# A change to a kernel

A Trainium2 kernel in raw Bass. Each change is traced through the code before it is run; then its result is given, and at the end why.

## The inputs

The reference program's inputs, by name, type and shape:

~~~text
x: float32 [32, 128, 512]
itok_B_0_7: int32 [32]
itok_B_0_8: int32 [32]
condB_tauraws: float32 [32]
cond_256: float32 [32, 128]
condB_bn2: float32 [32]
cond_1024: float32 [32, 512]
condB_zX: float32 [32]
condB_zY: float32 [32]
condB_zR: float32 [32]
L0_cond_weight: float32 [8, 512, 512]
L0_cond_bias: float32 [8, 512]
L1_cond_W1: float32 [10, 512, 128]
L1_cond_b1: float32 [10, 128]
L1_cond_W2: float32 [10, 128, 512]
L1_cond_b2: float32 [10, 512]
L1_cond_gamma: float32 [10, 512]
L1_cond_beta: float32 [10, 512]
L2_cond_tau_ctx: float32 []
L2_cond_Wg: float32 [512, 1024]
L2_cond_bg: float32 [512]
L2_cond_Wn1: float32 [128, 512]
L2_cond_bn1: float32 [128]
L2_cond_Wsoma: float32 [512, 512]
L2_cond_bsoma: float32 [512]
L2_cond_Wtemp: float32 [512, 512]
L2_cond_btemp: float32 [512]
L2_cond_Wout: float32 [512, 512]
L2_cond_gamma: float32 [512]
L2_cond_beta: float32 [512]
~~~

## The kernel

This version passes the check below. Parts that the changes do not touch are left out, as marked.

~~~python
import concourse.bass as bass
from concourse import mybir
from contextlib import ExitStack
def cond_resid_kernel(nc, x, xt, subject, language, tau, wn2, bn2, blend, zx, zy, zr, l0_w, l0_b,
                      l1_w1, l1_b1, l1_w2, l1_b2, l1_gamma, l1_beta, tau_ctx, wg, cols, wn1,
                      wsoma, wtemp, wout, l2_gamma, l2_beta, out):
    f32, f32r, bf16, i32 = mybir.dt.float32, mybir.dt.float32r, mybir.dt.bfloat16, mybir.dt.int32
    ALU, ACT, AX = mybir.AluOpType, mybir.ActivationFunctionType, mybir.AxisListType
    P = 128
    NB, T, C = x.shape
    NP = NB // 2
    NS = l0_w.shape[0]
    NL, _, H1 = l1_w1.shape
    D = tau.shape[0]
    HN = wn1.shape[1]
    CC = C // P
    W2 = 2 * T
    Q = 8
    NK = T // Q
    KG = P // D
    NG = NK // KG
    QUAD = 32
# ... lines 23 to 27 left out
    with ExitStack() as ctx:
        def sb(name, shape, dt=f32):
            return ctx.enter_context(nc.sbuf_tensor(name, shape, dt))
        def sem(name):
            return ctx.enter_context(nc.semaphore(name))
        wg_r = sb("wg_r", [P, 2, 2 * CC, C], f32r)
        wsoma_r = sb("wsoma_r", [P, 2, CC, C], f32r)
        wn1_r = sb("wn1_r", [P, 2, CC, HN], f32r)
# ... lines 36 to 38 left out
        vj = sb("vj", [P, Q, C], f32r)
        w0_land = sb("w0_land", [P, CC // 2, C])
        w0_r = sb("w0_r", [P, 2, CC, C], f32r)
# ... lines 42 to 61 stand in the diff
        spread = sb("spread", [P, KG, Q])
        blend_n = sb("blend_n", [P, C])
        ctx_decay = sb("ctx_decay", [P, 2, T])
# ... lines 65 to 68 left out
        cols_t = sb("cols_t", [P, 3 * CC + 1])
        bg_c, bsoma_c, btemp_c, bn1_c = (cols_t[:, 0:CC], cols_t[:, CC:2 * CC], cols_t[:, 2 * CC:3 * CC],
                                         cols_t[:, 3 * CC:3 * CC + 1])
# ... lines 72 to 77 stand in the diff
        for name, width in (("u", NG * C), ("acc", CC * W2), ("soma", CC * W2), ("prod", 2 * C), ("nb", C), ("x3", C),
                            ("mix", 2 * P), ("mixt", P), ("mixi", P), ("h1T", W2), ("m", W2),
                            ("tg", 2 * W2), ("mn", 2 * D), ("small", 64), ("x2b", 4 * C),
# ... lines 81 to 103 left out
        xs = buf("xs").rearrange("p (r c) -> p r c", r=2)
        xT = buf("xT").rearrange("p (a t) -> p a t", a=CC)
        actT = buf("actT").rearrange("p (a t) -> p a t", a=CC)
        hT = buf("actT")[:, 0:T]
# ... lines 108 to 112 left out
        xh = sb("xh", [P, 2, CC, T], f32r)
# ... lines 114 to 121 left out
        def scratch(width, dt=f32):
            v = work[:, prep[0]:prep[0] + width]
            prep[0] += width
            assert prep[0] <= plan["small"][0]
# ... lines 126 to 148 stand in the diff
        h1T_ps, mt_ps = B_MOD[:, 0:W2], B_MOD[:, W2:2 * W2]
        mn_ps = B_MOD[:, 0:W2].rearrange("p (r t) -> p r t", r=2)
        hT_ps = B_A1[:, 0:T]
        RING = bank[4:6]
        G_ROWS = bank[6:8]
        STATES = ((bank[4], bank[5], bank[6], bank[4]), (bank[5], bank[4], bank[7], bank[5]))
        SPREADS = bank[6:8]
        ident_ready = sem("ident_ready")
        raw_loaded = [sem(f"raw_loaded_{n}") for n in ("wg_ctx", "wg_x", "wsoma", "wtemp", "wout")]
        hi_made = sem("hi_made")
# ... lines 159 to 169 stand in the diff
        achain = sem("act_step_done")
        expo_ready = sem("expo_ready")
        raw_decay = sem("raw_decay")
        blend_turned = sem("blend_turned")
        blend_soft = sem("blend_soft")
        blend_back = sem("blend_back")
# ... lines 176 to 189 stand in the diff
            h1_done h1_ready mod_done mt_ready m_ready msh_ready ms_ready mn_turned mn_ready
            z2_done z2_summed wg_done tg_ready gT_ready g_turned ghi_ready glo_ready
# ... lines 192 to 195 left out
        S = {n: sem(n) for n in names}
        def live(p):
# ... lines 198 to 208 stand in the diff
            ADDS[n + 1] = ADDS[n] + (len(W_TILES[n // 2]) if n >= 2 else 0)
# ... lines 210 to 212 left out
        def _(sp):
# ... lines 214 to 220 stand in the diff
                    return bass.ds(sp.value_load(ids_sb[0:1, 0, b:b + 1], min_val=0, max_val=NS - 1), 1)
                def language_of(b):
                    return bass.ds(sp.value_load(ids_sb[0:1, 1, b:b + 1], min_val=0, max_val=NL - 1), 1)
                def load_w0(p, r, half):
# ... lines 225 to 228 left out
                    blocks = slice(half * P * CC // 2, (half + 1) * P * CC // 2)
# ... lines 230 to 236 left out
                def load_x(p, r):
                    b = 2 * p + r
                    if past(p, 1):
                        sp.wait_ge(S["x2b_ready"], b - 1)
                        sp.wait_ge(S["x2T_turned"], b - 1)
                    sp.dma_start(xs[:, r], x[b:b + 1].rearrange("a t c -> (a t) c")).then_inc(S[f"x_loaded_{r}"], 16)
                def load_w1(p, r):
                    b = 2 * p + r
# ... lines 245 to 250 stand in the diff
                        sp.wait_ge(S["l1_done"], b)
                    sp.dma_start(w2_t[:, :], l1_w2[language_of(b)].rearrange("l h c -> (l h) c")).then_inc(S["w2_loaded"], 16)
# ... lines 253 to 262 left out
                def store(p, r):
                    b = 2 * p + r
                    sp.wait_ge(S["fin_ready"], b + 1)
# ... lines 266 to 286 stand in the diff
                        load_xT(i + 3, 0)
# ... lines 288 to 292 left out
        def _(pool):
            g_ = nc.gpsimd
# ... lines 295 to 315 left out
            def mask_spread():
                pool.wait_ge(raw_decay, 2)
                g_.affine_select(out=spread[:, :, :], in_=spread[:, :, :], compare_op=ALU.is_ge, fill=0.0, base=0,
                                 pattern=[[-D, KG], [0, Q]], channel_multiplier=1).then_inc(pool_done, 1)
                pool.wait_ge(pool_done, n_done + 1)
# ... lines 321 to 347 stand in the diff
                at_ = 0
                for k_, j in enumerate(W_TILES[w]):
                    width = NK * (Q - j)
                    dst = acc_q[:, 2 * half:2 * half + 2, :, NK * j:T]
                    src = prod[:, n % 2, at_:at_ + 4 * width].rearrange("p (a r t) -> p a r t", a=2, r=2)
                    before = ADDS[n] + k_
# ... lines 354 to 380 left out
                g_.tensor_copy(zb[:, r], zt[:, b:b + 1, :].rearrange("p a z -> p (a z)")).then_inc(S["zb_set"], 1)
# ... lines 382 to 386 left out
                g_.tensor_tensor(mixt, neigh[:, :], zb[:, r, 1:2].to_broadcast([P, P]), ALU.mult).then_inc(S["mix_set"], 1)
                g_.tensor_tensor(mixi, ident[:, :], zb[:, r, 0:1].to_broadcast([P, P]), ALU.mult).then_inc(S["mix_set"], 1)
                pool.wait_ge(S["mix_set"], 3 * b + 2)
                g_.tensor_tensor(mix[:, r], mixt, mixi, ALU.add).then_inc(S["mix_set"], 1)
            def neighbours(p, r):
# ... lines 392 to 394 left out
                    pool.wait_ge(S["out_stored"], 16 * b)
# ... lines 396 to 418 stand in the diff
                    row_factors(i, 1)
                    mix_rows(i, 1)
                    rstd(mv_c, rs_c, 2, i, 0)
                    neighbours(i, 0)
                if i == -2:
# ... lines 424 to 430 stand in the diff
# ... lines 431 to 448 left out
# ... lines 449 to 458 stand in the diff
                    act.dma_start(dst, src).then_inc(const_loaded, 16)
                one(cols_t[:, :], cols)
                one(bl_raw[0:D, :], blend)
# ... lines 462 to 464 left out
                for dst, src in ((lnat[:, D:D + 1], tau), (bn2_c[:, :], bn2)):
                    one(dst, src.partition_broadcast(KG).rearrange("k (d a) -> k d a", a=1))
# ... lines 467 to 474 stand in the diff
                for a in range(CC):
                    a_.activation(parts[:, 0, a], raw[:, n % 2, a], ACT.Copy, scale=factor).then_inc(hi_made, 1)
            def w0_hi(p, r, half):
                b = 2 * p + r
                act.wait_ge(S["w0_loaded"], 32 * b + 16 * half + 16)
                if 2 * p + r:
                    act.wait_ge(S["l0_done"], b)
                a_.activation(w0_r[:, 0, half * CC // 2:(half + 1) * CC // 2], w0_land[:, :, :], ACT.Copy).then_inc(S["w0hi_ready"], 1)
            def x_hi(p, r):
                b = 2 * p + r
                act.wait_ge(S["xT_loaded"], 16 * (b + 1))
                if 2 * p + r:
                    act.wait_ge(S["l0_done"], b)
                a_.activation(xh[:, 0], xT, ACT.Copy).then_inc(S["xhi_ready"], 1)
            def x1_turned(p, r):
                b = 2 * p + r
                act.wait_ge(S["x1T_turned"], b + 1)
                if 2 * p + r:
                    act.wait_ge(S["l1_done"], b)
                a_.activation(actT, B_A1[:, :].rearrange("p (a t) -> p a t", a=CC), ACT.Copy).then_inc(S["x1T_ready"], 1)
# ... lines 495 to 501 stand in the diff
                if past(p, 1) and r == 0:
                    act.wait_ge(S["soma_done"], CC * p)
                a_.activation(x2h[:, 0, :, r * T:(r + 1) * T], B_A1[:, :].rearrange("p (a t) -> p a t", a=CC), ACT.Copy).then_inc(S["x2hi_ready"], 1)
# ... lines 505 to 512 left out
            def mod_hidden(p):
                act.wait_ge(S["h1_done"], p + 1)
                a_.activation(h1T, h1T_ps, ACT.Gelu, bias=bn1_c).then_inc(S["h1_ready"], 1)
# ... lines 516 to 552 left out
            def tn_copy(p, r):
                b = 2 * p + r
                act.wait_ge(S["spread_done"], NG * (b + 1))
                if r == 0:
                    act.wait_ge(S["acc_ready"], N_ADD * (p + 1))
                a_.activation(tn[:, r], SPREADS[r][:, :], ACT.Copy).then_inc(S["tn_ready"], 1)
            def t_hi(p, r):
                b = 2 * p + r
                act.wait_ge(S["temp_ready"], b + 1)
                if r == 0 and past(p, 1):
                    act.wait_ge(S["out_done"], b)
                a_.activation(th[:, 0, :, r], temp_q[:, r], ACT.Copy).then_inc(S["thi_ready"], 1)
# ... lines 565 to 587 left out
            def exps():
# ... lines 589 to 594 left out
                a_.activation(alpha_ctx, lnat[:, D + 1:D + 2], ACT.Exp).then_inc(achain, 1)
            def mod_weights():
                act.wait_ge(wn1_loaded, 16)
# ... lines 598 to 629 stand in the diff
# ... lines 630 to 634 left out
                if live(i + 1):
# ... lines 636 to 638 left out
# ... lines 639 to 664 stand in the diff
                if live(i + 1):
                    soma_gelu(i + 1, 2)
                    soma_gelu(i + 1, 3)
# ... lines 668 to 677 stand in the diff
# ... lines 678 to 686 left out
# ... lines 687 to 693 stand in the diff
                done[0] += 1
                dve.wait_ge(dchain, done[0])
            def lo_parts(n):
                _, parts, factor = MATRICES[n]
                for a in range(CC):
                    dve.wait_ge(hi_made, CC * n + a + 1)
                    v_.scalar_tensor_tensor(parts[:, 1, a], raw[:, n % 2, a], factor, parts[:, 0, a].bitcast(f32),
                                            ALU.mult, ALU.subtract).then_inc(lo_made, 1)
            def w0_lo(p, r, half):
                b = 2 * p + r
# ... lines 704 to 730 stand in the diff
                link(v_.tensor_copy(zt[:, :, 1], zraw[:, 1]))
# ... lines 732 to 737 stand in the diff
                link(v_.tensor_scalar(btemp_c, btemp_c, 0.5, None, ALU.mult))
                link(v_.tensor_scalar(e_k[:, 1:2], e_p, NK - 1, None, ALU.bitwise_and))
                link(v_.tensor_copy(k_f, e_k[:, 1:2]))
# ... lines 741 to 748 left out
                link(v_.tensor_scalar(keep, decay[:, :, :], 0.0, None, ALU.is_ge))
                link(v_.tensor_scalar(decay[:, :, :], decay[:, :, :], 0.0, None, ALU.max))
                link(v_.tensor_tensor(decay[:, :, :], decay[:, :, :],
# ... lines 752 to 762 stand in the diff
                for r in range(KG):
                    v_.tensor_tensor(bl_rep[:, :, r], bl_t, bl_m.unsqueeze(2).to_broadcast([P, CC, D]), ALU.mult).then_inc(blend_soft, 1)
            def decays():
# ... lines 766 to 768 left out
                link(v_.tensor_tensor(decay[:, :, :], decay[:, :, :], keep, ALU.mult))
# ... lines 770 to 794 stand in the diff
                v_.bn_stats(st_a, xs[:, r]).then_inc(S["st1_ready"], 1)
# ... lines 796 to 838 left out
                v_.scalar_tensor_tensor(g_a, tg[:, a % 2], 1.0, g_a, ALU.add, ALU.mult).then_inc(S["gT_ready"], 1)
# ... lines 840 to 848 left out
            def state_weights_lo(p, r):
                dve.wait_ge(S["amathi_ready"], 2 * p + r + 1)
                v_.tensor_tensor(amath[:, 1], amat, amath[:, 0].bitcast(f32), ALU.subtract).then_inc(S["amatlo_ready"], 1)
            def g_lo(p, r):
# ... lines 853 to 860 stand in the diff
                    dve.wait_ge(S["acc_ready"], N_ADD * p + ADDS[n - 1])
                at_ = 0
                for j in W_TILES[w]:
                    width = NK * (Q - j)
                    src = RING[n % 2][:, at_:at_ + 4 * width].rearrange("p (a r t) -> p a r t", a=2, r=2)
                    if n < 2:
                        dst = acc_q[:, 2 * half:2 * half + 2]
                    else:
                        dst = prod[:, n % 2, at_:at_ + 4 * width].rearrange("p (a r t) -> p a r t", a=2, r=2)
                    ins = v_.tensor_tensor(dst, src, g_q[:, 2 * half:2 * half + 2, :, 0:width], ALU.mult)
# ... lines 871 to 878 left out
            def temporal(p, r):
                b = 2 * p + r
                dve.wait_ge(S["tn_turned"], b + 1)
                if r == 0:
                    dve.wait_ge(S["acc_ready"], N_ADD * (p + 1))
                v_.tensor_tensor(temp_q[:, r].rearrange("p a (q k) -> p a q k", q=Q),
                                 B_C[:, :].rearrange("p (a k q) -> p a q k", a=CC, q=Q),
                                 acc_q[:, :, r].rearrange("p a (q k) -> p a q k", q=Q), ALU.add).then_inc(S["temp_ready"], 1)
# ... lines 887 to 915 left out
            def final_sum(p, r):
# ... lines 917 to 920 left out
                v_.scalar_tensor_tensor(nb, nb, zb[:, r, 2:3], B_C[:, :], ALU.mult, ALU.add).then_inc(S["lap_ready"], 1)
            def final(p, r):
                b = 2 * p + r
# ... lines 924 to 959 stand in the diff
# ... lines 960 to 986 left out
                if live(i + 1):
# ... lines 988 to 1002 stand in the diff
# ... lines 1003 to 1016 left out
                if live(i + 1):
# ... lines 1018 to 1027 stand in the diff
                if live(i + 1):
                    chunk_terms(i + 1, 3)
                if live(i + 2):
# ... lines 1031 to 1042 stand in the diff
                    chunk_terms(i + 1, 5)
# ... lines 1044 to 1056 left out
                if live(i + 1):
# ... lines 1058 to 1064 left out
                    blend_state(i + 1, 1, 0)
# ... lines 1066 to 1071 stand in the diff
        def _(pe):
            mm = nc.tensor.matmul
            def turn(dst, src):
                for a in range(CC):
                    ins = nc.tensor.transpose(dst[:, a * P:(a + 1) * P], src[:, a * P:(a + 1) * P], ident[:, :])
                return ins
            def rows_times(dst, act, weight, blocks, start, stop):
                for a in blocks:
                    for x_part, w_part in ((0, 0), (0, 1), (1, 0)):
                        ins = mm(dst, act[:, x_part, a], weight[:, w_part, a],
                                 start=(start and a == 0 and x_part + w_part == 0), stop=(stop and a == CC - 1 and x_part == 1))
                return ins
            def cols_times(dst, weight, act, first_block, o, onto=False):
                for a in range(CC):
                    for w_part, x_part in ((0, 0), (0, 1), (1, 0)):
                        ins = mm(dst, weight[:, w_part, first_block + a, o * P:(o + 1) * P], act[:, x_part, a],
# ... lines 1088 to 1091 left out
            def l0(p, r, blocks):
                b = 2 * p + r
                if blocks[0] == 0:
# ... lines 1095 to 1107 stand in the diff
                b = 2 * p + r
                pe.wait_ge(S["x1_ready"], b + 1)
                if r:
                    pe.wait_ge(S["x1T_ready"], b)
                elif past(p, 1):
                    pe.wait_ge(S["x2T_ready"], b)
# ... lines 1114 to 1132 stand in the diff
                if r:
# ... lines 1134 to 1137 left out
            def mod_hidden(p):
                pe.wait_ge(S["x2hi_ready"], 2 * p + 2)
                pe.wait_ge(S["x2lo_ready"], 2 * p + 2)
                if past(p, 1):
                    pe.wait_ge(S["mn_ready"], p)
                cols_times(h1T_ps, wn1_r, x2h, 0, 0).then_inc(S["h1_done"], 1)
# ... lines 1144 to 1239 left out
            def blend_rows():
                pe.wait_ge(blend_soft, KG)
                for a in range(CC):
                    ins = nc.tensor.transpose(bank[7][:, a * P:(a + 1) * P], bl_rep[:, a].rearrange("p r d -> p (r d)"), ident[:, :])
                ins.then_inc(blend_back, 1)
            FRONT, BACK = (0, 1), (2, 3)
            for i in STEPS:
                if live(i + 2):
                    l0(i + 2, 0, FRONT)
                    l0(i + 2, 0, BACK)
# ... lines 1250 to 1259 stand in the diff
                    tn_turn(i, 1)
# ... lines 1261 to 1285 stand in the diff
                    laplacian(i, 0)
# ... lines 1287 to 1290 left out
                if live(i + 1):
                    gate_x(i + 1, 2)
# ... lines 1293 to 1303 stand in the diff
# ... lines 1304 to 1326 left out
                if live(i + 1):
                    state(i + 1, 0, 0)
# ... lines 1329 to 1334 stand in the diff
                    state(i + 1, 1, 2)
# ... lines 1336 to 1363 left out
    shape = arrays["in_x"].shape
# ... lines 1365 to 1368 left out
~~~

## The check

Each version is built for the chip and then run in the instruction-level simulator with its race detector on. The run must end, and the outputs must be finite and agree with the reference within bounds. A version can fail by a data race, a semaphore race, a deadlock, NaN or inf, wrong values, a read of memory that it has not written, or a refusal by the build. The simulator fills memory that was never written with NaN and refuses most reads of bytes that still belong to an earlier tile. The race detector takes semaphore waits and drains, with what follows from them, as order. Queue order serves between TensorE's matmuls and transposes, except in the row-tile case below; on another engine it does not order a compute instruction's write after an earlier compute instruction's read, whatever the distance. It also counts as data races, when nothing orders them, two engines on one PSUM bank and 32-partition quadrant, reads included; two matmuls from different row tiles of one tiling mode into one bank and quadrant; and two Pool instructions in which different Q7 cores both read or both write the same 16 partitions, the cores being counted from each operand's start partition. A wait on an engine's compute instruction covers its earlier compute instructions. Most reads of SBUF or PSUM bytes last written under another tensor's name are refused, padding included.

## Change 1, to the kernel above

~~~diff
--- before.py
+++ after.py
@@ -42,20 +42,8 @@
         w1_t = sb("w1_t", [P, CC, H1])
         w2_t = sb("w2_t", [P, C])
         gamma_t = sb("gamma_t", [P, C])
-        PART_ROW = (0, 2 * QUAD, 3 * QUAD)
-        TB = {}
-        n_table = 0
-        for name, width in (("b0", C), ("b2", C), ("b1", H1)):
-            TB[name] = (n_table, width)
-            n_table += width
-        tables = sb("tables", [P, n_table], bf16)
-        def table(name):
-            o, w = TB[name]
-            return tables[:, o:o + w]
-        subj_hot = sb("subj_hot", [P, NB], bf16)
-        lang_hot = sb("lang_hot", [P, NB], bf16)
-        subj_rows = sb("subj_rows", [P, 2, T], bf16)
-        lang_rows = sb("lang_rows", [P, 2, T], bf16)
+        b0_t = sb("b0_t", [P, C])
+        b1_t = sb("b1_t", [P, 2])
         ident = sb("ident", [P, P])
         neigh = sb("neigh", [P, P])
         decay = sb("decay", [P, NK, D])
@@ -72,6 +60,7 @@
         bn2_c = sb("bn2_c", [P, 1])
         lo_rows = sb("lo_rows", [P, 1])
         scal = sb("scal", [P, 2])
+        b2_t = b0_t
         ids_sb = sb("ids_sb", [1, 2, NB], i32)
         n_work = 0
         plan = {}
@@ -126,23 +115,19 @@
             return v.bitcast(dt) if dt is not f32 else v
         raw = scratch(2 * CC * C).rearrange("p (s a c) -> p s a c", s=2, a=CC)
         early = scratch(2 * C)
-        table_raw = scratch(n_table)
         lnat, lnat2 = scratch(D + 2), scratch(D + 2)
         zraw = scratch(3 * NB).rearrange("p (z b) -> p z b", z=3)
-        idr = scratch(2 * NB, i32).rearrange("p (z b) -> p z b", z=2)
-        idf = scratch(2 * NB).rearrange("p (z b) -> p z b", z=2)
         wn1_raw, wn2_raw = scratch(CC * HN).rearrange("p (a h) -> p a h", a=CC), scratch(D)
         e_decay = early[:, 0:C].bitcast(i32).rearrange("p (k d) -> p k d", k=NK)
         keep = early[:, 0:C].rearrange("p (k d) -> p k d", k=NK)
         bl_raw = early[:, C:2 * C]
-        vtmp = early.rearrange("p (s c) -> p s c", s=2)
         e_spread = scratch(Q * KG, i32).rearrange("p (k q) -> p k q", q=Q)
         e_spread_f = scratch(Q * KG).rearrange("p (k q) -> p k q", q=Q)
         e_j, e_p, e_k = scratch(Q, i32), scratch(1, i32), scratch(2, i32)
         e_j_f, p_f, k_f, t_f, alpha_j, alpha_ctx = scratch(Q), scratch(1), scratch(1), scratch(1), scratch(Q), scratch(1)
         bl_m = scratch(CC)
         bl_t = scratch(CC * D).rearrange("p (a d) -> p a d", a=CC)
-        bl_rep = table_raw[:, 0:CC * KG * D].rearrange("p (a r d) -> p a r d", a=CC, r=KG)
+        bl_rep = scratch(CC * KG * D).rearrange("p (a r d) -> p a r d", a=CC, r=KG)
         bank = [ctx.enter_context(nc.psum_tensor(f"bank{i}", [P, C], f32)) for i in range(8)]
         B_A2, B_A1, B_MOD, B_C = bank[0:4]
         GATES = bank[4:8]
@@ -159,11 +144,10 @@
         lo_made = sem("lo_made")
         wn1_loaded = sem("wn1_loaded")
         wn_made = sem("wn_made")
+        wn_lo_made = sem("wn_lo_made")
         const_loaded = sem("const_loaded")
         const2_loaded = sem("const2_loaded")
         ids_loaded = sem("ids_loaded")
-        rows_zeroed = sem("rows_zeroed")
-        rows_loaded = sem("rows_loaded")
         iota_ready = sem("iota_ready")
         pool_done = sem("pool_done")
         dchain = sem("dve_step_done")
@@ -176,14 +160,11 @@
         blend_shift = sem("blend_shift")
         blend_exp = sem("blend_exp")
         blend_copied = sem("blend_copied")
-        vj_full = sem("vj_full")
         vj_hi = sem("vj_hi")
         vj_lo = sem("vj_lo")
-        tables_ready = sem("tables_ready")
-        hot_ready = sem("hot_ready")
         zt_ready = sem("zt_ready")
         names = """x_loaded_0 x_loaded_1 xT_loaded w0_loaded w1_loaded w2_loaded gamma_loaded beta_loaded out_stored
-            subj_set lang_set zb_set mix_set
+            b0_loaded b1_loaded b2_loaded xb0_ready xb2_ready zb_set mix_set
             xhi_ready xlo_ready w0hi_ready w0lo_ready l0_done x1_ready x1T_turned x1T_ready h_done h_ready
             l1_done y_ready st1_ready mv1_ready ve1_ready rs1_ready t1_ready xb_ready x2_ready
             x2T_turned x2hi_ready x2lo_ready x2T_ready x2b_ready
@@ -198,11 +179,11 @@
             return 0 <= p < NP
         def past(p, n):
             return p >= n
-        STEPS = range(-4, NP + 2)
+        STEPS = range(-3, NP + 2)
         MATRICES = [(wg[C:2 * C], wg_r[:, :, CC:2 * CC], 1.0), (wg[0:C], wg_r[:, :, 0:CC], 1.0),
                     (wsoma, wsoma_r, 1.0), (wtemp, wtemp_r, 1.0), (wout, wout_r, 0.5)]
         N_CONST = 9
-        N_CONST2 = 5
+        N_CONST2 = 3
         N_POOL = 4 + 4 + 2
         ADDS = [0] * (NT + 1)
         for n in range(NT):
@@ -214,7 +195,7 @@
             with nc.allow_non_contiguous_dma(reason="small constant rows and columns"):
                 sp.dma_start(ids_sb[0:1, 0, :], subject.rearrange("(a b) -> a b", a=1)).then_inc(ids_loaded, 16)
                 sp.dma_start(ids_sb[0:1, 1, :], language.rearrange("(a b) -> a b", a=1)).then_inc(ids_loaded, 16)
-                for dst, src in ((idr[:, 0], subject), (idr[:, 1], language), (zraw[:, 0], zx), (zraw[:, 1], zy), (zraw[:, 2], zr)):
+                for dst, src in ((zraw[:, 0], zx), (zraw[:, 1], zy), (zraw[:, 2], zr)):
                     sp.dma_start(dst, src.partition_broadcast(P)).then_inc(const2_loaded, 16)
                 sp.wait_ge(ids_loaded, 2 * 16)
                 def subject_of(b):
@@ -245,6 +226,20 @@
                     if b:
                         sp.wait_ge(S["h_done"], b)
                     sp.dma_start(w1_t[:, :, :], l1_w1[language_of(b)].rearrange("l (a p) h -> p (l a) h", p=P)).then_inc(S["w1_loaded"], 16)
+                def load_b0(p, r):
+                    b = 2 * p + r
+                    if b:
+                        sp.wait_ge(S["y_ready"], b)
+                    sp.dma_start(b0_t[:, :], l0_b[subject_of(b)].rearrange("l c -> (l c)").partition_broadcast(P)).then_inc(S["b0_loaded"], 16)
+                def load_b1(p, r):
+                    b = 2 * p + r
+                    if b:
+                        sp.wait_ge(S["h_ready"], b)
+                    sp.dma_start(b1_t[:, r:r + 1], l1_b1[language_of(b)].rearrange("l (h a) -> (l h) a", a=1)).then_inc(S["b1_loaded"], 16)
+                def load_b2(p, r):
+                    b = 2 * p + r
+                    sp.wait_ge(S["xb0_ready"], b + 1)
+                    sp.dma_start(b2_t[:, :], l1_b2[language_of(b)].rearrange("l c -> (l c)").partition_broadcast(P)).then_inc(S["b2_loaded"], 16)
                 def load_w2(p, r):
                     b = 2 * p + r
                     if b:
@@ -266,21 +261,27 @@
                     sp.dma_start(out[b:b + 1].rearrange("a t c -> (a t) c"), fin).then_inc(S["out_stored"], 16)
                 for i in STEPS:
                     if live(i + 2):
+                        load_b0(i + 2, 0)
                         load_x(i + 2, 0)
+                        load_b1(i + 2, 0)
                         load_w1(i + 2, 0)
                         load_w2(i + 2, 0)
                         load_gamma(i + 2, 0)
+                        load_b2(i + 2, 0)
                         load_beta(i + 2, 0)
                         load_w0(i + 2, 1, 0)
                         load_xT(i + 2, 1)
+                        load_b0(i + 2, 1)
                         load_x(i + 2, 1)
                     if live(i - 1):
                         store(i - 1, 1)
                     if live(i + 2):
                         load_w0(i + 2, 1, 1)
+                        load_b1(i + 2, 1)
                         load_w1(i + 2, 1)
                         load_w2(i + 2, 1)
                         load_gamma(i + 2, 1)
+                        load_b2(i + 2, 1)
                         load_beta(i + 2, 1)
                     if live(i + 3):
                         load_w0(i + 3, 0, 0)
@@ -321,27 +322,22 @@
                 g_.affine_select(out=spread[:, :, :], in_=spread[:, :, :], compare_op=ALU.is_ge, fill=0.0, base=D - 1,
                                  pattern=[[D, KG], [0, Q]], channel_multiplier=-1).then_inc(pool_done, 1)
                 pool.wait_ge(pool_done, n_done + 2)
-            def vj_lo_parts():
-                for j in range(Q):
-                    pool.wait_ge(vj_hi, j + 1)
-                    g_.tensor_tensor(vj[P // 2:P, j], vtmp[P // 2:P, j % 2], vj[P // 2:P, j].bitcast(f32), ALU.subtract).then_inc(vj_lo, 1)
-                pool.wait_ge(vj_lo, Q)
             def x_lo(p, r):
                 b = 2 * p + r
                 pool.wait_ge(S["xhi_ready"], b + 1)
                 if 2 * p + r:
                     pool.wait_ge(S["l0_done"], b)
                 g_.tensor_tensor(xh[:, 1], xT, xh[:, 0].bitcast(f32), ALU.subtract).then_inc(S["xlo_ready"], 1)
-            def subject_row(p, r):
-                b = 2 * p + r
-                if past(p, 1):
-                    pool.wait_ge(S["l1_done"], b - 1)
-                g_.tensor_copy(subj_rows[:, r], subj_hot[:, b:b + 1].to_broadcast([P, T])).then_inc(S["subj_set"], 1)
-            def language_row(p, r):
-                b = 2 * p + r
-                if past(p, 1):
-                    pool.wait_ge(S["l1_done"], b - 1)
-                g_.tensor_copy(lang_rows[:, r], lang_hot[:, b:b + 1].to_broadcast([P, T])).then_inc(S["lang_set"], 1)
+            def x_plus_b0(p, r):
+                b = 2 * p + r
+                pool.wait_ge(S["b0_loaded"], 16 * (b + 1))
+                pool.wait_ge(S[f"x_loaded_{r}"], 16 * (p + 1))
+                g_.tensor_tensor(xs[:, r], xs[:, r], b0_t[:, :], ALU.add).then_inc(S["xb0_ready"], 1)
+            def x1_plus_b2(p, r):
+                b = 2 * p + r
+                pool.wait_ge(S["b2_loaded"], 16 * (b + 1))
+                pool.wait_ge(S["x1_ready"], b + 1)
+                g_.tensor_tensor(b2_t[:, :], b2_t[:, :], xs[:, r], ALU.add).then_inc(S["xb2_ready"], 1)
             def add_terms(p, n):
                 pool.wait_ge(S["p_ready"], NT * p + n + 1)
                 w, half = n // 2, n % 2
@@ -396,23 +392,16 @@
                 g_.tensor_tensor(nb[:, 1:C - 1], x3[:, 0:C - 2], x3[:, 2:C], ALU.add).then_inc(S["nb_ready"], 1)
                 g_.tensor_tensor(nb[:, 0:C:C - 1], x3[:, 1:C - 1:C - 3], x3[:, 1:C - 1:C - 3], ALU.add).then_inc(S["nbe_ready"], 1)
             for i in STEPS:
-                if i == -2:
-                    pool.wait_ge(hot_ready, 2)
-                if live(i + 2):
-                    subject_row(i + 2, 0)
-                    language_row(i + 2, 0)
-                    subject_row(i + 2, 1)
-                    language_row(i + 2, 1)
+                if live(i + 2):
                     x_lo(i + 2, 1)
+                    x_plus_b0(i + 2, 0)
                     x_plus_beta(i + 2, 0)
+                    x1_plus_b2(i + 2, 0)
                 if i == 0:
                     pool.wait_ge(zt_ready, 1)
                 if live(i):
                     row_factors(i, 0)
                     mix_rows(i, 0)
-                if i == -2:
-                    mask_spread()
-                    vj_lo_parts()
                 if live(i + 2):
                     rstd(mv_a, rs_a, 1, i + 2, 0)
                 if live(i):
@@ -424,7 +413,12 @@
                     pool.wait_ge(const_loaded, N_CONST * 16)
                 if live(i + 2):
                     x2_plus_beta(i + 2, 0)
+                    x_plus_b0(i + 2, 1)
+                if i == -2:
+                    mask_spread()
+                if live(i + 2):
                     x_plus_beta(i + 2, 1)
+                    x1_plus_b2(i + 2, 1)
                 if live(i + 3):
                     x_lo(i + 3, 0)
                 if live(i):
@@ -449,10 +443,6 @@
         def _(act):
             a_ = nc.scalar
             with nc.allow_non_contiguous_dma(reason="small constant rows"):
-                act.wait_ge(rows_zeroed, 1)
-                for name, src in (("b0", l0_b), ("b1", l1_b1), ("b2", l1_b2)):
-                    o, w = TB[name]
-                    act.dma_start(table_raw[0:src.shape[0], o:o + w], src).then_inc(rows_loaded, 16)
                 def load_matrix(n):
                     act.dma_start(raw[:, n % 2], MATRICES[n][0].rearrange("(a p) c -> p a c", p=P)).then_inc(raw_loaded[n], 16)
                 def one(dst, src):
@@ -467,8 +457,6 @@
                 one(gamma2[:, :], l2_gamma.partition_broadcast(P))
                 one(beta2[:, :], l2_beta.partition_broadcast(P))
                 act.dma_start(wn1_raw, wn1.rearrange("(a p) h -> p a h", p=P)).then_inc(wn1_loaded, 16)
-                load_matrix(0)
-                load_matrix(1)
             def hi_parts(n):
                 act.wait_ge(raw_loaded[n], 16)
                 _, parts, factor = MATRICES[n]
@@ -495,7 +483,8 @@
             def relu(p, r):
                 b = 2 * p + r
                 act.wait_ge(S["h_done"], b + 1)
-                a_.activation(hT, hT_ps, ACT.Relu).then_inc(S["h_ready"], 1)
+                act.wait_ge(S["b1_loaded"], 16 * (b + 1))
+                a_.activation(hT, hT_ps, ACT.Relu, bias=b1_t[:, r:r + 1]).then_inc(S["h_ready"], 1)
             def x2_hi(p, r):
                 b = 2 * p + r
                 act.wait_ge(S["x2T_turned"], b + 1)
@@ -598,32 +587,40 @@
                 a_.activation(wn1_r[:, 0], wn1_raw, ACT.Copy).then_inc(wn_made, 1)
                 a_.activation(wn2_t[:, :].rearrange("p (r d) -> p r d", r=KG), wn2_raw.unsqueeze(1).to_broadcast([P, KG, D]), ACT.Copy).then_inc(wn_made, 1)
             def vj_hi_parts(distances):
+                act.wait_ge(blend_copied, 1)
                 for j in distances:
-                    act.wait_ge(vj_full, j + 1)
-                    a_.activation(vj[:, j], vtmp[:, j % 2], ACT.Copy).then_inc(vj_hi, 1)
+                    a_.activation(vj[:, j], blend_n[:, :], ACT.Copy, scale=alpha_j[:, j:j + 1]).then_inc(vj_hi, 1)
             def next_matrix(n):
                 act.wait_ge(lo_made, CC * (n - 1))
                 act.dma_start(raw[:, n % 2], MATRICES[n][0].rearrange("(a p) c -> p a c", p=P)).then_inc(raw_loaded[n], 16)
             for i in STEPS:
+                if i == -1:
+                    next_matrix(4)
+                    hi_parts(3)
+                if live(i + 2):
+                    x_hi(i + 2, 1)
+                    w0_hi(i + 2, 1, 0)
+                if live(i):
+                    t_hi(i, 0)
+                    tn_copy(i, 1)
+                if live(i + 1):
+                    mod_hidden(i + 1)
                 if i == -2:
+                    load_matrix(1)
                     exps()
                     mod_weights()
-                if live(i + 2):
-                    x_hi(i + 2, 1)
-                    w0_hi(i + 2, 1, 0)
-                if live(i):
-                    t_hi(i, 0)
-                    tn_copy(i, 1)
-                if live(i + 1):
-                    mod_hidden(i + 1)
                 if i == -1:
-                    hi_parts(4)
+                    next_matrix(3)
+                    hi_parts(2)
                 if live(i + 2):
                     x1_turned(i + 2, 0)
                 if live(i):
                     t_hi(i, 1)
                 if live(i + 2):
                     relu(i + 2, 0)
+                if i == -2:
+                    hi_parts(0)
+                if live(i + 2):
                     w0_hi(i + 2, 1, 1)
                 if live(i):
                     gate_tanh(i, 0)
@@ -639,26 +636,30 @@
                     mod_rows(i + 1)
                 if live(i):
                     square(i, 0)
-                if i == -2:
-                    hi_parts(0)
-                    vj_hi_parts(range(0, 4))
-                    next_matrix(2)
-                    hi_parts(1)
-                    vj_hi_parts(range(4, Q))
-                    next_matrix(3)
                 if live(i + 3):
                     x_hi(i + 3, 0)
+                if i == -2:
+                    hi_parts(1)
+                    next_matrix(2)
+                    vj_hi_parts(range(Q))
+                if i == -1:
+                    hi_parts(4)
+                if live(i + 3):
                     w0_hi(i + 3, 0, 0)
                 if live(i + 1):
                     wg_tanh(i + 1, 2)
                     wg_tanh(i + 1, 3)
                     amat_hi(i + 1, 0)
+                if i == -1:
+                    act.wait_ge(lo_made, 4 * CC)
+                if live(i + 1):
                     soma_gelu(i + 1, 0)
                     soma_gelu(i + 1, 1)
                 if live(i + 2):
                     x1_turned(i + 2, 1)
                     relu(i + 2, 1)
                 if i == -3:
+                    load_matrix(0)
                     logs()
                 if live(i + 3):
                     w0_hi(i + 3, 0, 1)
@@ -668,10 +669,6 @@
                     g_hi(i + 1, 0)
                 if live(i):
                     square(i, 1)
-                if i == -2:
-                    hi_parts(2)
-                    next_matrix(4)
-                    hi_parts(3)
                 if live(i + 2):
                     x2_hi(i + 2, 0)
                 if live(i + 1):
@@ -687,7 +684,6 @@
         @block.vector
         def _(dve):
             v_ = nc.vector
-            v_.memset(table_raw[0:QUAD, :], 0.0).then_inc(rows_zeroed, 1)
             done = [0]
             def link(ins):
                 ins.then_inc(dchain, 1)
@@ -704,27 +700,11 @@
                 dve.wait_ge(S["w0hi_ready"], 2 * b + half + 1)
                 blocks = slice(half * CC // 2, (half + 1) * CC // 2)
                 v_.tensor_tensor(w0_r[:, 1, blocks], w0_land[:, :, :], w0_r[:, 0, blocks].bitcast(f32), ALU.subtract).then_inc(S["w0lo_ready"], 1)
-            def bias_tables():
+            def low_rows():
                 for r in range(KG):
                     link(v_.memset(lo_rows[r * D:(r + 1) * D, :], float(r % 2)))
-                link(v_.memset(tables[QUAD:2 * QUAD, :], 0.0))
-                dve.wait_ge(rows_loaded, 3 * 16)
-                for part in range(3):
-                    rows = slice(PART_ROW[part], PART_ROW[part] + QUAD)
-                    if part:
-                        before = slice(PART_ROW[part - 1], PART_ROW[part - 1] + QUAD)
-                        link(v_.tensor_tensor(table_raw[rows, :], table_raw[before, :], tables[before, :], ALU.subtract))
-                    ins = v_.tensor_copy(tables[rows, :], table_raw[rows, :])
-                    link(ins)
-            def one_hots():
+            def lap_factors():
                 dve.wait_ge(const2_loaded, N_CONST2 * 16)
-                dve.wait_ge(iota_ready, 4)
-                link(v_.tensor_copy(idf, idr))
-                link(v_.tensor_scalar(e_k[:, 0:1], e_p, QUAD - 1, None, ALU.bitwise_and))
-                link(v_.tensor_copy(p_f, e_k[:, 0:1]))
-                v_.tensor_scalar(subj_hot[:, :], idf[:, 0], p_f, None, ALU.is_equal).then_inc(hot_ready, 1)
-                v_.tensor_scalar(lang_hot[:, :], idf[:, 1], p_f, None, ALU.is_equal).then_inc(hot_ready, 1)
-            def lap_factors():
                 link(v_.tensor_scalar(zt[:, :, 0], zraw[:, 2], 1.0, None, ALU.add))
                 link(v_.scalar_tensor_tensor(zt[:, :, 0], zraw[:, 0], -2.0, zt[:, :, 0], ALU.mult, ALU.add))
                 link(v_.scalar_tensor_tensor(zt[:, :, 0], zraw[:, 1], -2.0, zt[:, :, 0], ALU.mult, ALU.add))
@@ -732,6 +712,7 @@
                 link(v_.tensor_copy(zt[:, :, 2], zraw[:, 0]))
                 v_.tensor_scalar(zt[:, :, 3], zraw[:, 2], -1.0, None, ALU.mult).then_inc(zt_ready, 1)
             def exponents():
+                dve.wait_ge(iota_ready, 4)
                 dve.wait_ge(const_loaded, N_CONST * 16)
                 link(v_.tensor_scalar(bn2_c[:, :], bn2_c[:, :], 0.5, None, ALU.mult))
                 link(v_.tensor_scalar(bg_c, bg_c, 0.5, None, ALU.mult))
@@ -752,11 +733,12 @@
                                       lnat[:, 0:D].unsqueeze(1).to_broadcast([P, NK, D]), ALU.mult))
                 link(v_.tensor_copy(e_spread_f, e_spread))
                 v_.tensor_copy(e_j_f, e_j).then_inc(expo_ready, 1)
-            def blend_softmax():
+            def blend_shifted():
                 dve.wait_ge(blend_turned, 1)
                 bl_ps = bank[6][:, 0:CC * D].rearrange("p (a d) -> p a d", a=CC)
                 link(v_.tensor_reduce(out=bl_m, in_=bl_ps, op=ALU.max, axis=AX.X))
                 v_.tensor_tensor(bl_t, bl_ps, bl_m.unsqueeze(2).to_broadcast([P, CC, D]), ALU.subtract).then_inc(blend_shift, 1)
+            def blend_softmax():
                 dve.wait_ge(blend_exp, 1)
                 link(v_.tensor_reduce(out=bl_m, in_=bl_t, op=ALU.add, axis=AX.X))
                 link(v_.reciprocal(bl_m, bl_m))
@@ -770,25 +752,28 @@
                 link(v_.tensor_scalar(ctx_decay[:, :, :], ctx_decay[:, :, :], alpha_ctx, None, ALU.mult))
                 link(v_.memset(ctx_decay[:, :, 0:1], 0.0))
                 dve.wait_ge(blend_back, 1)
-                link(v_.tensor_copy(blend_n[:, :], bank[7][:, :]))
+                v_.tensor_copy(blend_n[:, :], bank[7][:, :]).then_inc(blend_copied, 1)
+                dve.wait_ge(blend_copied, 1)
             def mod_weights():
                 dve.wait_ge(wn_made, 1)
-                link(v_.tensor_tensor(wn1_r[:, 1], wn1_raw, wn1_r[:, 0].bitcast(f32), ALU.subtract))
-            def vj_parts(distances):
+                v_.tensor_tensor(wn1_r[:, 1], wn1_raw, wn1_r[:, 0].bitcast(f32), ALU.subtract).then_inc(wn_lo_made, 1)
+            def vj_lo_parts(distances):
+                lows = slice(P // 2, P)
                 for j in distances:
-                    if j >= 2:
-                        dve.wait_ge(vj_lo, j - 1)
-                    v_.tensor_scalar(vtmp[:, j % 2], blend_n[:, :], alpha_j[:, j:j + 1], None, ALU.mult).then_inc(vj_full, 1)
+                    dve.wait_ge(vj_hi, j + 1)
+                    v_.scalar_tensor_tensor(vj[lows, j], blend_n[lows, :], alpha_j[lows, j:j + 1], vj[lows, j].bitcast(f32),
+                                            ALU.mult, ALU.subtract).then_inc(vj_lo, 1)
             def x1_row(p, r):
                 b = 2 * p + r
                 dve.wait_ge(S["l0_done"], b + 1)
-                dve.wait_ge(S[f"x_loaded_{r}"], 16 * (p + 1))
+                dve.wait_ge(S["xb0_ready"], b + 1)
                 v_.tensor_tensor(xs[:, r], B_A2[:, :], xs[:, r], ALU.add).then_inc(S["x1_ready"], 1)
             def y_row(p, r):
                 b = 2 * p + r
                 dve.wait_ge(S["l1_done"], b + 1)
                 dve.wait_ge(S["xb_ready"], b + 1)
-                v_.tensor_tensor(xs[:, r], B_A2[:, :], xs[:, r], ALU.add).then_inc(S["y_ready"], 1)
+                dve.wait_ge(S["xb2_ready"], b + 1)
+                v_.tensor_tensor(xs[:, r], B_A2[:, :], b2_t[:, :], ALU.add).then_inc(S["y_ready"], 1)
             def y_stats(p, r):
                 b = 2 * p + r
                 dve.wait_ge(S["y_ready"], b + 1)
@@ -853,8 +838,10 @@
                 dve.wait_ge(S["ghi_ready"], 2 * p + r + 1)
                 v_.tensor_tensor(gh[:, 1], G_ROWS[r][:, :], gh[:, 0].bitcast(f32), ALU.subtract).then_inc(S["glo_ready"], 1)
             def chunk_terms(p, n):
+                w, half = n // 2, n % 2
+                if n < 2:
+                    dve.wait_ge(S["gT_ready"], CC * p + 2 * half + 2)
                 dve.wait_ge(S["w_done"], NT * p + n + 1)
-                w, half = n // 2, n % 2
                 if 2 <= n < 4 and past(p, 1):
                     dve.wait_ge(S["sghi_ready"], 2 * p)
                 if n >= 4:
@@ -924,36 +911,30 @@
                 dve.wait_ge(S["lap_ready"], b + 1)
                 dve.wait_ge(S["sq_ready"], b + 1)
                 v_.scalar_tensor_tensor(fin, sq, zb[:, r, 3:4], nb, ALU.mult, ALU.add).then_inc(S["fin_ready"], 1)
-            bias_tables()
-            one_hots()
+            low_rows()
             for i in STEPS:
+                if live(i + 2):
+                    x1_row(i + 2, 0)
+                if live(i):
+                    temporal(i, 0)
                 if i == -2:
-                    lap_factors()
                     blend_softmax()
+                    mod_weights()
                 if i == -1:
-                    lo_parts(4)
-                if live(i + 2):
-                    x1_row(i + 2, 0)
-                if live(i):
-                    temporal(i, 0)
+                    lo_parts(2)
                 if live(i + 2):
                     w0_lo(i + 2, 1, 0)
                 if live(i):
                     temporal_lo(i, 0)
                     temporal(i, 1)
                     temporal_lo(i, 1)
+                if live(i + 2):
+                    y_row(i + 2, 0)
+                    y_stats(i + 2, 0)
                 if i == -2:
                     decays()
-                    mod_weights()
-                    vj_parts(range(0, 2))
-                if live(i + 2):
-                    y_row(i + 2, 0)
-                    y_stats(i + 2, 0)
+                if live(i + 2):
                     w0_lo(i + 2, 1, 1)
-                if i == -2:
-                    lo_parts(0)
-                    vj_parts(range(2, Q))
-                if live(i + 2):
                     y_aggregate(i + 2, 0)
                 if live(i):
                     soma_gate(i, 0)
@@ -988,15 +969,20 @@
                     mod_scaled(i + 1)
                     mod_on_lo_rows(i + 1)
                     mod_split(i + 1)
+                if i == -1:
+                    lo_parts(3)
+                if live(i + 1):
                     gated(i + 1, 0)
                     gated(i + 1, 1)
                 if live(i):
                     final_sum(i, 0)
                     final(i, 0)
                 if i == -2:
-                    lo_parts(1)
+                    lo_parts(0)
                 if live(i + 2):
                     x1_row(i + 2, 1)
+                if i == -1:
+                    lo_parts(4)
                 if live(i + 3):
                     w0_lo(i + 3, 0, 0)
                 if live(i + 1):
@@ -1018,10 +1004,14 @@
                     chunk_terms(i + 1, 1)
                 if i == -3:
                     exponents()
+                    blend_shifted()
                 if live(i + 3):
                     w0_lo(i + 3, 0, 1)
                 if live(i + 1):
                     chunk_terms(i + 1, 2)
+                if i == -2:
+                    lap_factors()
+                    lo_parts(1)
                 if live(i + 2):
                     y_row(i + 2, 1)
                     y_stats(i + 2, 1)
@@ -1031,12 +1021,6 @@
                     y_aggregate(i + 2, 1)
                 if live(i + 1):
                     chunk_terms(i + 1, 4)
-                if i == -2:
-                    lo_parts(2)
-                    lo_parts(3)
-                    dve.wait_ge(pool_done, N_POOL)
-                    dve.wait_ge(vj_lo, Q)
-                    dve.wait_ge(wn_made, 2)
                 if live(i + 2):
                     centred(i + 2, 1)
                 if live(i + 1):
@@ -1066,6 +1050,8 @@
                     blend_state(i + 1, 1, 1)
                     blend_state(i + 1, 1, 2)
                     blend_state(i + 1, 1, 3)
+                if i == -2:
+                    vj_lo_parts(range(Q))
                 if live(i + 2):
                     x2_lo(i + 2, 1)
         @block.tensor
@@ -1095,13 +1081,11 @@
                     pe.wait_ge(S["xhi_ready"], b + 1)
                     pe.wait_ge(S["xlo_ready"], b + 1)
                     pe.wait_ge(S["w0lo_ready"], 2 * b + 1)
-                    pe.wait_ge(S["subj_set"], b + 1)
                     if 2 * p + r:
                         pe.wait_ge(S["y_ready"], b)
-                    mm(B_A2[:, :], subj_rows[:, r], table("b0"), start=True, stop=False)
                 else:
                     pe.wait_ge(S["w0lo_ready"], 2 * b + 2)
-                ins = rows_times(B_A2[:, :], xh, w0_r, blocks, False, True)
+                ins = rows_times(B_A2[:, :], xh, w0_r, blocks, True, True)
                 if blocks[-1] == CC - 1:
                     ins.then_inc(S["l0_done"], 1)
             def x1_turn(p, r):
@@ -1114,19 +1098,16 @@
                 turn(B_A1, xs[:, r]).then_inc(S["x1T_turned"], 1)
             def hidden(p, r):
                 b = 2 * p + r
-                pe.wait_ge(S["lang_set"], b + 1)
                 pe.wait_ge(S["x1T_ready"], b + 1)
-                mm(hT_ps, table("b1"), lang_rows[:, r], start=True, stop=False)
                 pe.wait_ge(S["w1_loaded"], 16 * (b + 1))
                 for a in range(CC):
-                    ins = mm(hT_ps, w1_t[:, a], actT[:, a], start=False, stop=(a == CC - 1))
+                    ins = mm(hT_ps, w1_t[:, a], actT[:, a], start=(a == 0), stop=(a == CC - 1))
                 ins.then_inc(S["h_done"], 1)
             def adapter(p, r):
                 b = 2 * p + r
-                mm(B_A2[:, :], lang_rows[:, r], table("b2"), start=True, stop=False)
                 pe.wait_ge(S["h_ready"], b + 1)
                 pe.wait_ge(S["w2_loaded"], 16 * (b + 1))
-                mm(B_A2[:, :], hT, w2_t[:, :], start=False, stop=True).then_inc(S["l1_done"], 1)
+                mm(B_A2[:, :], hT, w2_t[:, :], start=True, stop=True).then_inc(S["l1_done"], 1)
             def x2_turn(p, r):
                 b = 2 * p + r
                 pe.wait_ge(S["x2_ready"], b + 1)
@@ -1250,10 +1231,11 @@
                 if live(i):
                     tn_turn(i, 0)
                     spread_states(i, 1)
+                if i == -1:
+                    pe.wait_ge(wn_made, 2)
+                    pe.wait_ge(wn_lo_made, 1)
                 if live(i + 1):
                     mod_hidden(i + 1)
-                if i == -2:
-                    blend_rows()
                 if live(i + 2):
                     x1_turn(i + 2, 0)
                 if live(i):
@@ -1261,25 +1243,34 @@
                 if live(i + 2):
                     hidden(i + 2, 0)
                     adapter(i + 2, 0)
+                if i == 0:
+                    pe.wait_ge(lo_made, 4 * CC)
                 if live(i):
                     gate_part(i, 0)
                     gate_part(i, 1)
                     gate_part(i, 2)
                     gate_part(i, 3)
+                if i == -1:
+                    pe.wait_ge(lo_made, CC)
                 if live(i + 1):
                     gate_ctx(i + 1, 0)
                     gate_ctx(i + 1, 1)
                 if i == 0:
-                    pe.wait_ge(lo_made, CC * len(MATRICES))
+                    pe.wait_ge(lo_made, 5 * CC)
                 if live(i):
                     project(i, 0)
                 if live(i + 1):
                     gate_ctx(i + 1, 2)
                     gate_ctx(i + 1, 3)
+                if i == -2:
+                    blend_rows()
                 if live(i + 2):
                     l0(i + 2, 1, FRONT)
                 if live(i + 1):
                     mod(i + 1)
+                if i == -1:
+                    pe.wait_ge(lo_made, 2 * CC)
+                if live(i + 1):
                     gate_x(i + 1, 0)
                     gate_x(i + 1, 1)
                 if live(i):
@@ -1293,11 +1284,15 @@
                     gate_x(i + 1, 3)
                 if live(i):
                     project(i, 1)
+                if i == -1:
+                    pe.wait_ge(lo_made, 3 * CC)
                 if live(i + 1):
                     soma_part(i + 1, 0)
                     soma_part(i + 1, 1)
                 if live(i + 2):
                     x1_turn(i + 2, 1)
+                if i == -1:
+                    pe.wait_ge(vj_lo, Q)
                 if live(i + 1):
                     chunk_weights(i + 1, 0)
                     chunk_weights(i + 1, 1)
@@ -1329,6 +1324,9 @@
                     state(i + 1, 0, 1)
                     state(i + 1, 0, 2)
                     state(i + 1, 0, 3)
+                if i == -1:
+                    pe.wait_ge(pool_done, N_POOL)
+                if live(i + 1):
                     spread_states(i + 1, 0)
                     state(i + 1, 1, 0)
                     state(i + 1, 1, 1)
~~~

### Trace

1. Hunks in order.
- SBUF: `tables`, `subj_hot`, `lang_hot`, `subj_rows` and `lang_rows` go; `b0_t` and `b1_t` come, and `b2_t = b0_t`.
- Scratch: `table_raw`, `idr`, `idf` and `vtmp` go; `bl_rep` gets its own scratch.
- Semaphores: `wn_lo_made`, `b0_loaded`, `b1_loaded`, `b2_loaded`, `xb0_ready` and `xb2_ready` come; the row, table, one-hot and `vj_full` ones go.
- `STEPS` starts at -3; `N_CONST2` becomes 3.
- SP: `load_b0`, `load_b1`, `load_b2`, placed around the other loads.
- Pool: `x_plus_b0` and `x1_plus_b2` come; `vj_lo_parts` leaves.
- Activation: biased Relu, vj straight from `blend_n`, and the matrix loads and hi parts in new places.
- Vector: `low_rows`, split softmax, `vj_lo_parts`, `x1_row` and `y_row` with new waits, moved `lo_parts`.
- TensorE: bias matmuls removed, new start flags, one-time waits moved between stages.

2. Constants. `const2_loaded` is raised by three DMAs, zx, zy and zr, each by 16. `N_CONST2 * 16` is 48, so `lap_factors` has its full count. The iota wait moved into `exponents`, ahead of its reads of `e_p`.

3. Does the aliased `b2_t` lose data? For row b, `load_b0` waits `y_ready >= b`, so the last reader of row b-1 is done. Pool waits `b0_loaded >= 16(b+1)`, adds into `xs[:, r]` and raises `xb0_ready`. `load_b2` waits `xb0_ready >= b+1` before overwriting. Pool then waits `b2_loaded` and `x1_ready`, and `y_row` waits `xb2_ready`. For b=0, 1 and the last row the chain is the same, and only one DMA per semaphore is in flight. The name is one tensor, so no foreign bytes are read. The data order is sound; queue order is a separate question.

4. Bias shapes. `b1_t[:, r:r + 1]` is a per-partition column filled from `l1_b1`. Relu waits `16 * (b + 1)`, and `load_b1` waits `h_ready >= b`, so at most one such load is outstanding. ScalarE computes func(scale * in + bias), as the Trainium skill's ScalarE page states, so the operand is legal.

5. PSUM flags. `hidden` now has `start=(a == 0)` and `adapter` has `start=True`. `rows_times` receives start True for both FRONT and BACK, but its expression also asks `a == 0` and parts 0,0. BACK holds blocks 2 and 3, so it never starts again. The accumulation over the two halves survives.

6. Can SP reach the loads that Pool needs? Step i=-2, p=0. SP issues `load_b0(0,0)`, `load_x(0,0)`, `load_b1`, `load_w1`, `load_w2`, `load_gamma`, then `load_b2(0,0)`, which holds SP at `sp.wait_ge(S["xb0_ready"], 1)`. Behind it stand `load_beta`, `load_w0(i + 2, 1, 0)` and `load_xT(i + 2, 1)`. Pool in step -2 begins with `x_lo(i + 2, 1)`, so b=1, with `pool.wait_ge(S["xhi_ready"], 2)`. Only after it comes `x_plus_b0(i + 2, 0)`, the sole producer of `xb0_ready` 1.

7. Who gives `xhi_ready` 2? In step -3 `x_hi(i + 3, 0)` gives 1. The second is `x_hi(i + 2, 1)`, with `act.wait_ge(S["xT_loaded"], 32)`. SP's printed `load_xT(i + 3, 0)` in step -3 gives 16; the other 16 comes from `load_xT(i + 2, 1)`, behind the blocked `load_b2`. The circle closes: SP waits for Pool, Pool for Activation, Activation for SP. No semaphore starts above 0 and no condition skips a link. The body of `load_xT` is left out, but its place in the printed SP loop is plain. Other engines cannot free any of the three.

8. The matrix chain, independently. In step -3 Activation runs `load_matrix(0)`. In step -2 it runs `load_matrix(1)`, `hi_parts(0)`, `hi_parts(1)` and `next_matrix(2)`. So `hi_made` ends at 2*CC, and Vector's `lo_parts(0)` and `lo_parts(1)` bring `lo_made` to 2*CC. `next_matrix(2)` needs CC, which is met.

9. Step -1 on Activation opens with `next_matrix(4)`, that is `act.wait_ge(lo_made, 3 * CC)`. The missing CC increments come from `lo_parts(2)`, whose first wait is `hi_made >= 2 * CC + 1`. That increment is made by `hi_parts(2)`, which Activation issues later in the same step, after `next_matrix(3)`. Could another producer raise `hi_made`? Only `hi_parts` does in the printed code. So Activation waits for Vector and Vector for Activation. Behind this, `hi_parts(3)` waits `raw_loaded[3]`, whose DMA `next_matrix(3)` is also still ahead. Here is a second circle, also on every schedule.

10. Remaining places. The vj path is ordered: `vj_hi` waits `blend_copied`, the low parts wait `vj_hi >= j + 1`, and TensorE waits `vj_lo >= Q` before the chunk weights. `wn_lo_made` and `wn_made` are awaited before `mod_hidden` at i=-1. `bl_rep` is written by `blend_softmax` before `blend_rows` waits `blend_soft >= KG`. Removing `tables` and the hot rows frees more SBUF than `b0_t` and `b1_t` take where the widths are visible; the space sum is skipped as growth is small.

11. Weighing. The buffers and flags are ordered. The SP, Pool and Activation circle in step -2 is certain and is met first; the Activation and Vector circle in step -1 would stop the kernel even without it. Nothing suggests an earlier race or unwritten read. The forecast is that the run never ends.

Verdict before the run: it deadlocks (chance of passing: 2 in 100).

### Result

The version deadlocked.

~~~text
DeadlockException: Deadlock detected!
simulate(): machine quiescent with 22 timeline(s) still parked — deadlock:
  core 0 I-11725: parked on SemWait { wait: SyncWait { sync_type: semaphore, id: 150, ant_name: Some("x1_ready"), wait_mode: sem_ge_imm, wait_value: Some(1), wait_reg: None }, receive_overhead_ns: 29 }
  core 0 I-164: parked on SemWait { wait: SyncWait { sync_type: semaphore, id: 141, ant_name: Some("xb0_ready"), wait_mode: sem_ge_imm, wait_value: Some(1), wait_reg: None }, receive_overhead_ns: 0 }
  core 0 I-4783: parked on SemWait { wait: SyncWait { sync_type: semaphore, id: 145, ant_name: Some("xhi_ready"), wait_mode: sem_ge_imm, wait_value: Some(2), wait_reg: None }, receive_overhead_ns: 8 }
  core 0 I-6561: parked on SemWait { wait: SyncWait { sync_type: semaphore, id: 131, ant_name: Some("xT_loaded"), wait_mode: sem_ge_imm, wait_value: Some(32), wait_reg: None }, receive_overhead_ns: 4 }
  core 0 I-8531: parked on SemWait { wait: SyncWait { sync_type: semaphore, id: 141, ant_name: Some("xb0_ready"), wait_mode: sem_ge_imm, wait_value: Some(1), wait_reg: None }, receive_overhead_ns: 7 }
[cut]
~~~

## Trying a fix

Steps 6 and 7 found it: SP and Vector park on `xb0_ready` 1, Pool on `xhi_ready` 2, Activation on `xT_loaded` 32; the message is cut. Pool must run `x_plus_b0` before `x_lo`. Step 9's circle needs matrices 2 and 3 handled in order.

~~~diff
--- before.py
+++ after.py
@@ -394,6 +394,6 @@
             for i in STEPS:
                 if live(i + 2):
+                    x_plus_b0(i + 2, 0)
                     x_lo(i + 2, 1)
-                    x_plus_b0(i + 2, 0)
                     x_plus_beta(i + 2, 0)
                     x1_plus_b2(i + 2, 0)
@@ -596,6 +596,6 @@
             for i in STEPS:
                 if i == -1:
-                    next_matrix(4)
-                    hi_parts(3)
+                    next_matrix(3)
+                    hi_parts(2)
                 if live(i + 2):
                     x_hi(i + 2, 1)
@@ -611,6 +611,6 @@
                     mod_weights()
                 if i == -1:
-                    next_matrix(3)
-                    hi_parts(2)
+                    next_matrix(4)
+                    hi_parts(3)
                 if live(i + 2):
                     x1_turned(i + 2, 0)
~~~

`x_plus_b0(0, 0)` needs only loads that SP issues before `load_b2`, so SP reaches `load_xT`. The swapped blocks raise `hi_made` in the order in which Vector reads it, so each `next_matrix` wait is met. No count or space changes. The remaining risk is a hidden second fault: `x_plus_b0(i + 2, 1)` stands behind `x2_plus_beta(i + 2, 0)`, whose producer is left out, and the reused scratch may race. A pass is likelier than not. Chance of passing: 66 in 100.

The patched version passed the check.

The run ends and the outputs agree, so no fault that the forecast feared showed; it was not run on a chip. The patch cures the deadlock by reordering two queues and keeps the whole change. What it gives up is that `x_lo(i + 2, 1)` now queues behind the loads that `x_plus_b0(i + 2, 0)` awaits. Neither reordering was tested alone, so the need for the second rests on step 9.

## Why change 1 failed

The deciding rule, from the code, is that no semaphore wait may depend, through other engines, on an instruction queued behind it. Before the change the bias rows were loaded once ahead of the steps, so SP had no `load_b2` wait in front of `load_xT(i + 2, 1)`, and Activation took `hi_parts(2)` before `next_matrix(4)`. A chip would hang too: the waits are real instructions, and the Trainium skill's page on debugging hangs lists an unsatisfiable set of semaphore waits as a cause.

The trace in hindsight. The forecast of a deadlock was right, and steps 6 and 7 decided it.

Step 7 relied on the place of `load_xT`, whose body is left out; the parked wait on `xT_loaded` settles that doubt.

Step 9's second circle recounts correctly, but no run showed its effect alone: the first run stopped in step -2, and the patched version mends both circles at once: the first by running `x_plus_b0(i + 2, 0)` ahead of `x_lo(i + 2, 1)`, the second by issuing `next_matrix(4)` after `hi_parts(2)`. The failing run did not test the data orders closed in steps 3, 4 and 10; the patched version passed with them in place.

To carry over. When a change adds or moves a wait for another engine, list the instructions queued behind it and follow what waits for them, through every engine. If the awaited producer needs one of them, or stands in its own queue behind an instruction that does, directly or through other engines, the kernel cannot move.
